# A change to a kernel

A Trainium2 kernel in Tile for eight cores. Each change is traced through the code before it is run; then its result is given, and at the end why.

## The inputs

From the reference program:

~~~python
kernel_name = 'mk_conv_preact_d2_conv_nhwc768_r2_94e408'
~~~

The reference program's inputs, by name, type and shape, before any split over the cores:

~~~text
x: bfloat16 [4, 32, 32, 384]
L0_conv_in_proj_w: bfloat16 [384, 384]
L0_conv_conv_w: bfloat16 [192, 1, 3, 3]
L0_conv_conv_b: bfloat16 [192]
L0_conv_x_proj_w: bfloat16 [4, 56, 192]
L0_conv_dt_projs_w: bfloat16 [4, 192, 24]
L0_conv_dt_projs_b: bfloat16 [4, 192]
L0_conv_A_logs: bfloat16 [768, 16]
L0_conv_Ds: bfloat16 [768]
L0_conv_out_norm_g: bfloat16 [192]
L0_conv_out_norm_b: bfloat16 [192]
L0_conv_out_proj_w: bfloat16 [384, 192]
L1_conv_w_qkv: bfloat16 [384, 1152]
L1_conv_b_qkv: bfloat16 [1152]
L1_conv_w_proj: bfloat16 [384, 384]
L1_conv_b_proj: bfloat16 [384]
L1_conv_rel_pos_h: bfloat16 [95, 32]
L1_conv_rel_pos_w: bfloat16 [95, 32]
~~~

## The kernel

This version passes the check below. Lines that stand in the diff are not repeated here, as marked.

~~~python
import ml_dtypes
import numpy as np
import concourse.bass as bass
import concourse.tile as tile
from concourse import mybir
from concourse.libnrt import PhysicalAddress, logical_to_physical_core_id
from concourse.replica_groups import get_dma_mask_from_physical
F32 = mybir.dt.float32
BF = mybir.dt.bfloat16
AF = mybir.ActivationFunctionType
ALU = mybir.AluOpType
AX = mybir.AxisListType
PSUM = bass.MemoryType.PSUM
GROUPS = [list(range(8))]
def input_shard_spec():
    return {
        "x": (("core_a", "core_b"), None, None, None),
        "L0_conv_dt_projs_w": (None, "hbm", None),
        "L0_conv_dt_projs_b": (None, "hbm"),
    }
def _np_consts():
    bf = ml_dtypes.bfloat16
    c = {}
    c["ident"] = np.eye(128, dtype=np.float32).astype(bf)
    w = np.zeros((128, 184), np.float32)
    for p in range(128):
        w[p, 88 + p // 16] = 1.0
    c["sel"] = w.astype(bf)
    g = np.zeros((384, 32), np.float32)
    g[np.arange(384), np.arange(384) // 12] = 1.0
    c["grp"] = (g / 12).astype(np.float32).reshape(3, 128, 32).transpose(1, 0, 2).copy()
    c["grpt"] = g.T.copy()
    e = -np.ones((96, 2, 96), np.float32)
    e[np.arange(96), 0, np.arange(96)] = 191.0
    c["cen"] = e.astype(bf)
    c["zero"] = np.zeros((128, 512), np.float32).astype(bf)
    t = np.arange(1024, dtype=np.float32)
    freqs = (1.0 / np.float32(10000.0) ** (np.arange(0, 32, 4, dtype=np.float32)[:8] / np.float32(32))).astype(np.float32)
    f = np.concatenate([(t % 32)[:, None] * freqs[None], np.floor(t / 32)[:, None] * freqs[None]], -1)
    cosf, sinf = np.cos(f), np.sin(f)
    p = np.arange(128) % 32
    sgn = np.where(p % 2 == 0, -1.0, 1.0)[:, None]
    co = cosf[:, p // 2].T
    si = sinf[:, p // 2].T * sgn
    sc = np.float32(32 ** -0.5)
    c["ropeq"] = np.stack([co, si], 1).astype(bf)
    c["ropek"] = np.stack([co * sc, si * sc], 1).astype(bf)
    ks = np.zeros((4, 128, 1024), np.float32)
    tt = np.arange(1024)
    for h in range(4):
        a, b, m = ((h + 1) % 4) * 32, ((h + 2) % 4) * 32, ((h + 3) % 4) * 32
        ks[h, a + tt // 32, tt] = 1.0
        ks[h, b + tt % 32, tt] = 1.0
        ks[h, m, tt] = 1.0
    c["kstat"] = ks.astype(bf)
    return c
def kernel(tc, ins, outs):
    nc = tc.nc
    out = outs[0]
    V, S, G, T, Y = nc.vector, nc.scalar, nc.gpsimd, nc.tensor, nc.sync
    consts = {k: nc.inline_tensor(v, name=f"c_{k}") for k, v in _np_consts().items()}
    pid = nc.partition_id()
    half = pid % 2
    other = (pid + 1) % 2
    from contextlib import ExitStack
    with ExitStack() as es:
        P = es.enter_context(tc.tile_pool(name="pers", bufs=1))
        W = es.enter_context(tc.tile_pool(name="work", bufs=2))
        esC = ExitStack()
        C = esC.enter_context(tc.tile_pool(name="scanp", bufs=1))
        esA = ExitStack()
        A = esA.enter_context(tc.tile_pool(name="pa", bufs=1))
        PS = es.enter_context(tc.tile_pool(name="ps", bufs=1, space=PSUM))
        def big(name):
            return PS.tile([128, 1024], F32, name=name, tag="big", bufs=2)
        def small(name):
            return PS.tile([128, 512], F32, name=name, tag="small", bufs=3)
        def opst(name):
            return PS.tile([128, 512], F32, name=name, tag="ops", bufs=1)
        def mm(o, l, r, start=True, stop=True):
            return T.matmul(o, l, r, start=start, stop=stop)
        xtok = A.tile([128, 8, 384], BF, name="xtok")
        xv = ins["x"][0].rearrange("h w c -> (h w) c").rearrange("(i p) c -> p i c", p=128)
        for i in range(4):
            Y.dma_start(out=xtok[:, 2 * i:2 * i + 2, :], in_=xv[:, 2 * i:2 * i + 2, :])
        ident = P.tile([128, 128], BF, name="ident")
        S.dma_start(out=ident[:], in_=consts["ident"][:])
        grp = P.tile([128, 3, 32], F32, name="grp")
# ... lines 89 to 128 stand in the diff
        G.memset(mhalf[:], -0.5)
        def group_stats(bs):
            mv = W.tile([128, 3, 2], F32, name="mv")
            for i in range(3):
                V.bn_aggr(mv[:, i, :], bs[:, i, :, :])
            m2 = W.tile([128, 3, 1], F32, name="m2")
            V.tensor_tensor(m2[:], mv[:, :, 0:1], mv[:, :, 0:1], ALU.mult)
            V.tensor_tensor(mv[:, :, 1:2], mv[:, :, 1:2], m2[:], ALU.add)
            gp = opst("gp")
            for i in range(3):
                mm(gp[0:32, 0:2], grp[:, i, :], mv[:, i, :], start=(i == 0), stop=(i == 2))
            gs = W.tile([32, 4], F32, name="gs")
            V.tensor_copy(gs[:, 0:2], gp[0:32, 0:2])
            V.tensor_tensor(gs[:, 2:3], gs[:, 0:1], gs[:, 0:1], ALU.mult)
            V.scalar_tensor_tensor(gs[:, 3:4], gs[:, 1:2], 1e-5, gs[:, 2:3], ALU.add, ALU.subtract)
            G.tensor_tensor(gs[:, 1:2], gs[:, 3:4], mhalf[0:32, 0:1], ALU.pow)
            V.scalar_tensor_tensor(gs[:, 2:3], gs[:, 0:1], -1.0, gs[:, 1:2], ALU.mult, ALU.mult)
            gb = opst("gb")
            for i in range(3):
                mm(gb[:, 2 * i:2 * i + 2], grpt[:, i * 128:(i + 1) * 128], gs[:, 1:3])
            rs = W.tile([128, 3, 2], F32, name="rs")
            V.tensor_copy(rs[:], gb[:, 0:6].rearrange("p (a b) -> p a b", a=3))
            return rs
        xT = P.tile([128, 3, 1024], BF, name="xT")
        bs0 = W.tile([128, 3, 2, 6], F32, name="bs")
        for n in range(2):
            for c in range(3):
                pt = small("xps")
                for i in range(4):
# ... lines 158 to 187 stand in the diff
            mm(pt[0:24, k * 96:(k + 1) * 96], dtw[:, k, :], ident[0:96, 0:96])
        V.tensor_copy(dtT[:], pt[0:24, 0:384].rearrange("p (k d) -> p k d", k=4))
        MT = A.tile([96, 2, 4, 96], BF, name="MT")
        for s in range(2):
            pt = small("mt")
# ... lines 193 to 260 stand in the diff
        ropeq = P.tile([128, 2, 512], BF, name="ropeq")
        ropek = P.tile([128, 2, 1024], BF, name="ropek")
        kext = P.tile([128, 12, 1024], BF, name="kext")
# ... lines 264 to 298 stand in the diff
        onec = P.tile([96, 1], BF, name="onec")
        G.memset(onec[:], 1.0)
# ... lines 301 to 306 stand in the diff
                S.copy(ws[:, :, 0:1], wv[:, :, 1:2])
                S.copy(ws[:, :, 1:2], wv[:, :, 0:1])
                yield
            pt = small("relt")
            mm(pt[:, 0:47], relp[0:47, 0, :, :].rearrange("p a b -> p (a b)"), ident[0:47, 0:47])
            mm(pt[:, 64:127], relp[0:63, 1, :, :].rearrange("p a b -> p (a b)"), ident[0:63, 0:63])
            S.copy(rt[:, 0:47], pt[:, 0:47])
            S.copy(rt[:, 64:127], pt[:, 64:127])
            yield
            for hh in range(4):
                r = slice(32 * hh, 32 * hh + 32)
                for dst, n, o, blk in ((bdh, 16, 31, (hh + 1) % 4), (bdw, 32, 64 + 31, (hh + 2) % 4)):
                    b = rt[r, o:o + 1]
                    S.copy(dst[r, :, blk, :], bass.AP(b.tensor, b.offset, [b.ap[0], [1, n], [-1, 32]]))
                yield
            pt = small("bpv_ps")
            for i in range(3):
# ... lines 324 to 359 stand in the diff
        WB = es.enter_context(tc.tile_pool(name="wb", bufs=2, reuse_waits="tile"))
        yy = B.tile([96, 1024], BF, name="yy")
        yo = B.tile([96, 1024], BF, name="yo")
        S.copy(yy[:, 0:512], yps[0:96, 0:512])
        V.tensor_copy(yy[:, 512:1024], yps[0:96, 512:1024])
        with tc.collective(replica_groups=GROUPS, shared_outs=[yo[:]], sems=1) as cc:
            for arm in tc.SwitchCoreId([mybir.EngineType.Pool], n=128):
                l = arm.logical
                d = logical_to_physical_core_id(l ^ 1, arm.node_id_4, trn_type="TRN2")
                pa = PhysicalAddress.from_phys(d)
                mask = get_dma_mask_from_physical(arm.pa.phys, d)
# ... lines 371 to 377 stand in the diff
        ycp, yg = [], B.tile([96, 2, 1024], BF, name="yg")
        yc = B.tile([96, 2, 1024], BF, name="yc")
        sq = B.tile([96, 2, 1024], BF, name="sq")
        for n in range(2):
            pt = big(f"yc{n}")
            for s in range(2):
                for s2 in range(2):
                    mm(pt[0:96, H2[s]], cen[:, (s + s2) % 2, :], ys[s2][:, H2[n]], start=(s2 == 0), stop=(s2 == 1))
            for s in range(2):
                S.activation(sq[:, s, H2[n]], pt[0:96, H2[s]], AF.Square, scale=1.0 / 192)
            for s in range(2):
                V.tensor_tensor(yc[:, s, H2[n]], pt[0:96, H2[s]], gsz[:, s, H2[n]], ALU.mult)
        for n in range(2):
            vp = small("vp")
            for i in range(4):
                for s in range(2):
                    c0 = n * 512 + i * 128
                    mm(vp[:, i:i + 1], sq[:, s, c0:c0 + 128], onec[:], start=(s == 0), stop=(s == 1))
            rstd = W.tile([128, 4], F32, name="rstd")
            V.tensor_scalar(rstd[:], vp[:, 0:4], 1.0 / 192, 1e-5, ALU.mult, ALU.add)
            rstb = W.tile([128, 4], BF, name="rstb")
            G.tensor_tensor(rstb[:], rstd[:], mhalf[:, 0:4], ALU.pow)
            rp = opst("rp")
            for i in range(4):
                mm(rp[0:96, i * 128:(i + 1) * 128], rstb[:, i:i + 1].broadcast_to([128, 96]), ident[:])
            for s in range(2):
                V.tensor_tensor(yg[:, s, H2[n]], yc[:, s, H2[n]], rp[0:96, :], ALU.mult)
            for i in range(3):
                pt = small("x1p")
                mm(pt[:], ident[:], xT[:, i, H2[n]], start=True, stop=False)
                for s in range(2):
                    mm(pt[:], woT[:, s, i * 128:(i + 1) * 128], bsz[:, s, H2[n]], start=False, stop=False)
                for s in range(2):
                    mm(pt[:], woT[:, s, i * 128:(i + 1) * 128], yg[:, s, H2[n]], start=False, stop=(s == 1))
                V.bn_stats(bs1[:, i, n, :], pt[:])
                S.copy(x1[:, i, H2[n]], pt[:])
        G.tensor_copy(x1q[:], x1[:, :, bass.ds(half * 512, 512)])
        rs1 = group_stats(bs1)
        x2 = B.tile([128, 3, 1024], BF, name="x2")
        x2q = B.tile([128, 3, 512], BF, name="x2q")
        for i in range(3):
            V.tensor_scalar(x2q[:, i, :], x1q[:, i, :], rs1[:, i, 0:1], rs1[:, i, 1:2], ALU.mult, ALU.add)
        for n in range(2):
            for i in range(3):
                if n == 0:
                    V.tensor_scalar(x2[:, i, H2[n]], x1[:, i, H2[n]], rs1[:, i, 0:1], rs1[:, i, 1:2], ALU.mult, ALU.add)
                else:
                    S.activation(x2[:, i, H2[n]], x1[:, i, H2[n]], AF.Identity, scale=rs1[:, i, 0:1], bias=rs1[:, i, 1:2])
        def qkv_group(g):
            add = V if g == 0 else G
            prod = []
            for a, wt in ((0, wq), (1, wqs)):
                pt = small("qps")
                for i in range(3):
                    mm(pt[:], wt[:, i, g * 128:(g + 1) * 128], x2q[:, i, :], start=(i == 0), stop=(i == 2))
                m_ = WB.tile([128, 512], BF, name=f"qm{a}")
                V.scalar_tensor_tensor(m_[:], pt[:], bq[:, a, g:g + 1], ropeq[:, a, :], ALU.add, ALU.mult)
                prod.append(m_)
                yield
            qst = WB.tile([128, 3, 512], BF, name="qst")
            qr = qst[:, 0, :]
            add.tensor_tensor(qr, prod[0][:], prod[1][:], ALU.add)
            prod = []
            for a, wt in ((0, wq), (1, wqs)):
                m_ = WB.tile([128, 1024], BF, name=f"km{a}")
                for n in range(2):
                    pt = small("kps")
                    for i in range(3):
                        mm(pt[:], wt[:, i, 384 + g * 128:384 + (g + 1) * 128], x2[:, i, H2[n]], start=(i == 0), stop=(i == 2))
                    V.scalar_tensor_tensor(m_[:, H2[n]], pt[:], bq[:, a, 3 + g:4 + g], ropek[:, a, H2[n]], ALU.add, ALU.mult)
                    yield
                prod.append(m_)
            kr = WB.tile([128, 1024], BF, name="kr")
            add.tensor_tensor(kr[:], prod[0][:], prod[1][:], ALU.add)
            rh = small("rh")
            for h in range(16):
                mm(rh[:, h * 32:(h + 1) * 32], bdh[:, h, :, :].rearrange("p a b -> p (a b)"), qst[:, 0, h * 32:(h + 1) * 32])
            S.copy(qst[:, 1, :], rh[:])
            yield
            rw = small("rw")
            qv = qst[:, 0, :].rearrange("p (h w) -> p w h", w=32)
            for w in range(32):
                mm(rw[:, w * 16:(w + 1) * 16], bdw[:, w, :, :].rearrange("p a b -> p (a b)"), qv[:, w, :])
            S.copy(qst[:, 2, :].rearrange("p (h w) -> p w h", w=32), rw[:].rearrange("p (w h) -> p w h", h=16))
            for hh in range(4):
                r = slice(32 * hh, 32 * hh + 32)
                Y.dma_start(out=qext[r, 4 * g + hh, :], in_=qst[r, 0, :])
                Y.dma_start(out=kext[r, 4 * g + hh, :], in_=kr[r, :])
            for hh in range(4):
                r = slice(32 * hh, 32 * hh + 32)
                Y.dma_start(out=qext[r, 4 * g + (hh + 3) % 4, :], in_=qst[r, 1, :])
                Y.dma_start(out=qext[r, 4 * g + (hh + 2) % 4, :], in_=qst[r, 2, :])
            yield
        for _ in qkv_group(0):
            pass
        for tk in range(8):
            pt = small("vps")
            for i in range(3):
                mm(pt[:, 0:384], x2[:, i, tk * 128:(tk + 1) * 128], wq[:, i, 768:1152], start=(i == 0), stop=(i == 2))
            S.copy(vext[:, tk, :, 0:32], pt[:, 0:384].rearrange("p (h d) -> p h d", h=12))
        CH = [(0, 1), (2, 3)]
        steps = [(c, hd) for c in range(len(CH)) for hd in range(12)]
        every = [B.tile([128, 8, 2, 384], BF, name=f"every{c}") for c in range(len(CH))]
        osu = [B.tile([128, 2, 12, 33], F32, name=f"osu{c}") for c in range(len(CH))]
        fin = [B.tile([128, 2, 384], BF, name=f"fin{c}") for c in range(len(CH))]
        for e in every:
            G.memset(e[:], 0.0)
        mxs, prs = {}, {}
        def row_max(s, i):
            c, hd = steps[s]
            qt = CH[c][i]
            pt = big("sqk")
            for u in range(2):
                mm(pt[:, u * 512:(u + 1) * 512], qext[:, hd, qt * 128:(qt + 1) * 128], kext[:, hd, u * 512:(u + 1) * 512])
            mx = WB.tile([128, 1], BF, name="mx", bufs=6)
            V.tensor_reduce(mx[:], pt[:], AX.X, ALU.max, negate=True)
            mr = 32 * ((hd + 3) % 4)
            Y.dma_start(out=qext[mr:mr + 1, hd, qt * 128:(qt + 1) * 128], in_=mx[:])
        def expo(s, j):
            c, hd = steps[s]
            q0 = CH[c][0] * 128
            if j == 0:
                prs[s] = WB.tile([128, 8, 256], BF, name="pr", bufs=3)
            pt = small("sps")
            for u in range(2):
                kt = 2 * j + u
                mm(pt[:, u * 256:(u + 1) * 256], kext[:, hd, kt * 128:(kt + 1) * 128], qext[:, hd, q0:q0 + 256])
            S.activation(prs[s][:, 2 * j:2 * j + 2, :], pt[:].rearrange("p (a b) -> p a b", a=2), AF.Exp)
        ops_t = {}
        def pv(s, i):
            c, hd = steps[s]
            if i == 0:
                ops_t[s] = opst("ops")
            for kt in range(8):
                mm(ops_t[s][:, i * 33:(i + 1) * 33], prs[s][:, kt, i * 128:(i + 1) * 128], vext[:, kt, hd, :], start=(kt == 0), stop=(kt == 7))
            if i == 1:
                S.copy(osu[c][:, :, hd, :], ops_t[s][:, 0:66].rearrange("p (a b) -> p a b", a=2))
        ov = out.rearrange("b h w c -> (b h w) c").rearrange("(r a p) c -> p r a c", r=8, p=128)
        def finish(c):
            rc = WB.tile([128, 24, 1], F32, name="rc")
            ou = osu[c][:].rearrange("p a h d -> p (a h) d")
            V.reciprocal(rc[:], ou[:, :, 32:33])
            osb = WB.tile([128, 2, 384], BF, name="osb")
            for a in range(2):
# ... lines 522 to 528 stand in the diff
                V.tensor_copy(oT[:], pt[:, 0:384])
                fp = small("fp")
                mm(fp[:, 0:384], one1[:], bpv[:], start=True, stop=False)
                for i in range(3):
                    mm(fp[:, i * 128:(i + 1) * 128], x1q[:, i, qt * 128:(qt + 1) * 128], ident[:], start=False, stop=False)
                for i in range(3):
                    mm(fp[:, 0:384], oT[:, i * 128:(i + 1) * 128], wp[:, i, :], start=False, stop=(i == 2))
                S.copy(fin[c][:, a, :], fp[:, 0:384])
                yield
            with tc.collective(replica_groups=GROUPS, shared_outs=[every[c][:]], sems=1, stream=f"gather{c}") as cc:
                for arm in tc.SwitchCoreId([mybir.EngineType.Pool], n=128):
                    l = arm.logical
                    r = l % 8
                    phys = [logical_to_physical_core_id(l - r + i, arm.node_id_4, trn_type="TRN2") for i in range(8)]
                    if r:
                        pa = PhysicalAddress.from_phys(phys[0])
                        mask = get_dma_mask_from_physical(arm.pa.phys, phys[0])
                        cc.remote_dma(every[c][:, r, :, :], fin[c][:], remote_sem=cc.sems[0], pid=pa.pnc, routing_id=pa.rid, dma_engine_mask=mask)
                    else:
                        cc.wait_entry_barrier(synchronizes=[every[c][:]])
                        n = sum(bin(get_dma_mask_from_physical(phys[i], phys[0])).count("1") for i in range(1, 8))
                        cc.wait_inc(cc.sems[0], n, acquire=[every[c][:]])
            a0, a1 = CH[c][0], CH[c][-1] + 1
            qs = (G, G) if c == 0 else (Y, S)
            qs[0].dma_start(out=ov[:, 0, a0:a1, :], in_=fin[c][:])
            for r in range(1, 8):
                qs[r % 2].dma_start(out=ov[:, r, a0:a1, :], in_=every[c][:, r, :, :])
# ... lines 556 to 561 stand in the diff
                    row_max(s + 2, i)
                if 0 <= s < NS:
                    expo(s, 2 * i)
                    expo(s, 2 * i + 1)
                if s >= 1:
                    pv(s - 1, i)
                for it in side:
                    next(it, None)
            if s in (1, 5):
                for _ in side[0]:
                    pass
# ... lines 573 to 577 stand in the diff
~~~

## The check

Each version is built for the chip and then run in the instruction-level simulator with its race detector on. The run must end, and the outputs must be finite and agree with the reference within bounds. A version can fail by a data race, a semaphore race, a deadlock, NaN or inf, wrong values, a read of memory that it has not written, or a refusal by the build. The simulator fills memory that was never written with NaN and refuses most reads of bytes that still belong to an earlier tile. Tile gives a tile its slot at its first write; tiles of one tag take their slots in the order in which the code first writes them, while other ready work may be reordered; a deadlock over slots is found when the kernel is built.

## Change 1, to the kernel above

~~~diff
--- before.py
+++ after.py
@@ -89,40 +89,41 @@
         S.dma_start(out=grp[:], in_=consts["grp"][:])
         grpt = P.tile([32, 384], F32, name="grpt")
         S.dma_start(out=grpt[:], in_=consts["grpt"][:])
-        w1 = A.tile([96, 4, 384], BF, name="w1")
-        wi = ins["L0_conv_in_proj_w"]
-        Y.dma_start(out=w1[:, 0, :], in_=wi[bass.ds(half * 96, 96), :])
-        Y.dma_start(out=w1[:, 1, :], in_=wi[bass.ds(other * 96, 96), :])
-        Y.dma_start(out=w1[:, 2, :], in_=wi[bass.ds(half * 96 + 192, 96), :])
-        Y.dma_start(out=w1[:, 3, :], in_=wi[bass.ds(other * 96 + 192, 96), :])
+        w1 = A.tile([96, 2, 2, 384], BF, name="w1")
+        wi = ins["L0_conv_in_proj_w"].rearrange("(g h p) c -> h p g c", g=2, h=2)
         cw = A.tile([96, 2, 9], BF, name="cw")
         cwv = ins["L0_conv_conv_w"].rearrange("d a y x -> d (a y x)")
         vecs = P.tile([96, 3, 2], BF, name="vecs")
         xpw = A.tile([112, 2, 2, 96], BF, name="xpw")
-        xpv = ins["L0_conv_x_proj_w"].rearrange("k c d -> (k c) d")
+        xpv = ins["L0_conv_x_proj_w"].rearrange("k c d -> (k c) d").rearrange("(q m) d -> m q d", q=2)
         xpd = A.tile([24, 2, 4, 96], BF, name="xpd")
-        wo = A.tile([128, 3, 2, 96], BF, name="wo")
+        wo = C.tile([128, 3, 2, 96], BF, name="wo")
         wov = ins["L0_conv_out_proj_w"].rearrange("(i p) d -> p i d", p=128)
-        for s, hv in ((0, half), (1, other)):
+        hs = ((0, half), (1, other))
+        def vec_load(q, nm):
+            for s, hv in hs:
+                Y.dma_start(out=vecs[:, q, s:s + 1], in_=ins[nm].rearrange("(d o) -> d o", o=1)[bass.ds(hv * 96, 96), :])
+        for s, hv in hs:
+            Y.dma_start(out=w1[:, s, :, :], in_=wi[bass.ds(hv, 1), :, :, :])
+        for s, hv in hs:
             Y.dma_start(out=cw[:, s, :], in_=cwv[bass.ds(hv * 96, 96), :])
-            for q, nm in enumerate(("L0_conv_conv_b", "L0_conv_out_norm_g", "L0_conv_out_norm_b")):
-                Y.dma_start(out=vecs[:, q, s:s + 1], in_=ins[nm].rearrange("(d o) -> d o", o=1)[bass.ds(hv * 96, 96), :])
-            for q in range(2):
-                S.dma_start(out=xpw[:, q, s, :], in_=xpv[q * 112:(q + 1) * 112, bass.ds(hv * 96, 96)])
-            for k in range(4):
-                S.dma_start(out=xpd[:, s, k, :], in_=ins["L0_conv_x_proj_w"][k, 0:24, bass.ds(hv * 96, 96)])
-            Y.dma_start(out=wo[:, :, s, :], in_=wov[:, :, bass.ds(hv * 96, 96)])
         dtw = A.tile([96, 4, 24], BF, name="dtw")
         Y.dma_start(out=dtw[:], in_=ins["L0_conv_dt_projs_w"].rearrange("k d r -> d k r"))
+        for s, hv in hs:
+            Y.dma_start(out=xpd[:, s, :, :], in_=ins["L0_conv_x_proj_w"].rearrange("k c d -> c k d")[0:24, :, bass.ds(hv * 96, 96)])
+        for s, hv in hs:
+            Y.dma_start(out=xpw[:, :, s, :], in_=xpv[:, :, bass.ds(hv * 96, 96)])
+        vec_load(0, "L0_conv_conv_b")
         dtb = A.tile([96, 4], BF, name="dtb")
         Y.dma_start(out=dtb[:], in_=ins["L0_conv_dt_projs_b"].rearrange("k d -> d k"))
-        alog = A.tile([48, 128], BF, name="alog")
-        av = ins["L0_conv_A_logs"].rearrange("r n -> (r n)").rearrange("(k h j p) -> h k j p", k=4, h=2, j=12)
-        for k in range(4):
-            Y.dma_start(out=alog[12 * k:12 * k + 12, :], in_=av[bass.ds(half, 1), k, :, :])
+        alog = A.tile([12, 4, 128], BF, name="alog")
+        av = ins["L0_conv_A_logs"].rearrange("r n -> (r n)").rearrange("(k h j p) -> h j k p", k=4, h=2, j=12)
+        Y.dma_start(out=alog[:], in_=av[bass.ds(half, 1), :, :, :])
         dsk = A.tile([96, 4], BF, name="dsk")
         dsv = ins["L0_conv_Ds"].rearrange("(k d) -> d k", k=4)
         Y.dma_start(out=dsk[:], in_=dsv[bass.ds(half * 96, 96), :])
+        for s, hv in hs:
+            Y.dma_start(out=wo[:, :, s, :], in_=wov[:, :, bass.ds(hv * 96, 96)])
         sel = P.tile([128, 184], BF, name="sel")
         S.dma_start(out=sel[:], in_=consts["sel"][:])
         mhalf = P.tile([128, 8], F32, name="mhalf")
@@ -158,30 +159,27 @@
                     mm(pt[:, i * 128:(i + 1) * 128], xtok[:, 4 * n + i, c * 128:(c + 1) * 128], ident[:])
                 V.bn_stats(bs0[:, c, n, :], pt[:])
                 S.copy(xT[:, c, n * 512:(n + 1) * 512], pt[:])
-        xn = A.tile([128, 3, 1024], BF, name="xn")
+        H2 = (slice(0, 512), slice(512, 1024))
+        xn = C.tile([128, 3, 1024], BF, name="xn")
+        def warm(n, src):
+            for _ in range(n):
+                pt = small("warm")
+                mm(pt[:], ident[:], src)
+        warm(10, xT[:, 2, H2[1]])
         rs0 = group_stats(bs0)
-        for i in range(3):
-            V.tensor_scalar(xn[:, i, :], xT[:, i, :], rs0[:, i, 0:1], rs0[:, i, 1:2], ALU.mult, ALU.add)
-        w1T = A.tile([128, 3, 4, 96], BF, name="w1T")
+        for n in range(2):
+            for i in range(3):
+                V.tensor_scalar(xn[:, i, H2[n]], xT[:, i, H2[n]], rs0[:, i, 0:1], rs0[:, i, 1:2], ALU.mult, ALU.add)
+        w1T = C.tile([128, 3, 2, 2, 96], BF, name="w1T")
         for c in range(3):
             pt = small("w1t")
             for g in range(4):
-                mm(pt[:, g * 96:(g + 1) * 96], w1[:, g, c * 128:(c + 1) * 128], ident[0:96, 0:96])
-            V.tensor_copy(w1T[:, c, :, :], pt[:, 0:384].rearrange("p (a b) -> p a b", a=4))
+                mm(pt[:, g * 96:(g + 1) * 96], w1[:, g // 2, g % 2, c * 128:(c + 1) * 128], ident[0:96, 0:96])
+            V.tensor_copy(w1T[:, c, :, :, :], pt[:, 0:384].rearrange("p (a b c) -> p a b c", a=2, b=2))
         dg = A.tile([96, 2, 9, 96], BF, name="dg")
         for s in range(2):
-            V.tensor_tensor(dg[:, s, :, :], ident[0:96, 0:96].unsqueeze(1).broadcast_to([96, 9, 96]),
+            G.tensor_tensor(dg[:, s, :, :], ident[0:96, 0:96].unsqueeze(1).broadcast_to([96, 9, 96]),
                             cw[:, s, :].unsqueeze(2).broadcast_to([96, 9, 96]), ALU.mult)
-        xpB = A.tile([96, 2, 4, 8, 16], BF, name="xpB")
-        xpC = A.tile([96, 2, 4, 8, 16], BF, name="xpC")
-        for s in range(2):
-            pt = small("xpt")
-            for q in range(2):
-                mm(pt[0:96, q * 112:(q + 1) * 112], xpw[:, q, s, :], ident[0:112, 0:112])
-            pv = pt[0:96, 0:224].rearrange("p (k c) -> p k c", k=4)
-            for k in range(4):
-                V.tensor_copy(xpB[:, s, k, :, :], pv[:, k, 24:40].unsqueeze(1).broadcast_to([96, 8, 16]))
-                V.tensor_copy(xpC[:, s, k, :, :], pv[:, k, 40:56].unsqueeze(1).broadcast_to([96, 8, 16]))
         dtT = A.tile([24, 4, 96], BF, name="dtT")
         pt = small("dtt")
         for k in range(4):
@@ -193,68 +191,82 @@
             for k in range(4):
                 mm(pt[0:96, k * 96:(k + 1) * 96], xpd[:, s, k, :], dtT[:, k, :])
             V.tensor_copy(MT[:, s, :, :], pt[0:96, 0:384].rearrange("p (k d) -> p k d", k=4))
-        woT = P.tile([96, 2, 384], BF, name="woT")
+        xpB = C.tile([96, 2, 4, 8, 16], BF, name="xpB")
+        xpC = C.tile([96, 2, 4, 8, 16], BF, name="xpC")
         for s in range(2):
-            pt = small("wot")
-            for i in range(3):
-                mm(pt[0:96, i * 128:(i + 1) * 128], wo[:, i, s, :], ident[:])
-            V.tensor_copy(woT[:, s, :], pt[0:96, 0:384])
+            pt = small("xpt")
+            for q in range(2):
+                mm(pt[0:96, q * 112:(q + 1) * 112], xpw[:, q, s, :], ident[0:112, 0:112])
+            pv = pt[0:96, 0:224].rearrange("p (k c) -> p k c", k=4)
+            V.tensor_copy(xpB[:, s, :, :, :], pv[:, :, 24:40].unsqueeze(2).broadcast_to([96, 4, 8, 16]))
+            V.tensor_copy(xpC[:, s, :, :, :], pv[:, :, 40:56].unsqueeze(2).broadcast_to([96, 4, 8, 16]))
         Acol = C.tile([128, 48], F32, name="Acol")
         pt = small("alt")
-        mm(pt[:, 0:48], alog[:], ident[0:48, 0:48])
+        for k in range(4):
+            mm(pt[:, 12 * k:12 * k + 12], alog[:, k, :], ident[0:12, 0:12])
         V.tensor_scalar(Acol[:], pt[:, 0:48], 80.0, None, ALU.min)
         dsum = A.tile([96, 1], F32, name="dsum")
         V.tensor_reduce(dsum[:], dsk[:], AX.X, ALU.add)
         dsd = C.tile([96, 96], BF, name="dsd")
         V.tensor_scalar(dsd[:], ident[0:96, 0:96], dsum[:, 0:1], None, ALU.mult)
+        woT = P.tile([96, 2, 384], BF, name="woT")
         pad = A.tile([96, 2, 34, 34], BF, name="pad")
         G.memset(pad[:], 0.0)
-        sz = A.tile([96, 2, 1024], BF, name="sz")
+        xc = C.tile([96, 2, 1024], BF, name="xc")
+        xcc = C.tile([96, 2, 1024], BF, name="xcc")
         gsz = P.tile([96, 2, 1024], BF, name="gsz")
         bsz = P.tile([96, 2, 1024], BF, name="bsz")
-        xc = C.tile([96, 2, 1024], BF, name="xc")
-        for g in range(4):
-            pt = big(f"ip{g}")
-            for n in range(2):
-                for c in range(3):
-                    mm(pt[0:96, n * 512:(n + 1) * 512], w1T[:, c, g, :], xn[:, c, n * 512:(n + 1) * 512], start=(c == 0), stop=(c == 2))
-            if g < 2:
-                V.tensor_copy(pad[:, g, 1:33, 1:33], pt[0:96, :].rearrange("p (h w) -> p h w", h=32))
-            else:
-                S.activation(sz[:, g - 2, :], pt[0:96, :], AF.Silu)
-        for s in range(2):
-            pt = big(f"cv{s}")
-            for n in range(2):
-                for tp in range(9):
-                    dy, dx = tp // 3, tp % 3
-                    mm(pt[0:96, n * 512:(n + 1) * 512], dg[:, s, tp, :], pad[:, s, 16 * n + dy:16 * n + dy + 16, dx:dx + 32], start=(tp == 0), stop=(tp == 8))
-            S.activation(xc[:, s, :], pt[0:96, :], AF.Silu, bias=vecs[:, 0, s:s + 1])
-        xcc = C.tile([96, 2, 1024], BF, name="xcc")
-        for s in range(2):
-            V.tensor_copy(xcc[:, s, :].rearrange("p (w h) -> p w h", w=32), xc[:, s, :].rearrange("p (h w) -> p w h", w=32))
         delta = C.tile([96, 4, 1024], BF, name="delta")
         du = C.tile([96, 4, 1024], BF, name="du")
         Br = C.tile([128, 4, 1024], BF, name="Br")
         Cr = C.tile([128, 4, 1024], BF, name="Cr")
-        for k in range(4):
+        def in_proj(s, g, n):
+            pt = small(f"ip{g}")
+            for c in range(3):
+                mm(pt[0:96, :], w1T[:, c, s, g, :], xn[:, c, H2[n]], start=(c == 0), stop=(c == 2))
+            return pt
+        def bc_rep(k, which, eng):
             src = xc if k % 2 == 0 else xcc
-            pt = big(f"dt{k}")
+            wt, dst = ((xpB, Br), (xpC, Cr))[which]
+            pt = big(f"bc{k}")
             for n in range(2):
                 for s in range(2):
-                    mm(pt[0:96, n * 512:(n + 1) * 512], MT[:, s, k, :], src[:, s, n * 512:(n + 1) * 512], start=(s == 0), stop=(s == 1))
-            S.activation(delta[:, k, :], pt[0:96, :], AF.Softplus, bias=dtb[:, k:k + 1])
-            V.tensor_tensor(du[:, k, :], delta[:, k, :], src[:, 0, :], ALU.mult)
-            for wt, dst in ((xpB, Br), (xpC, Cr)):
-                pt = big(f"bc{k}")
+                    mm(pt[:, H2[n]], wt[:, s, k, :, :].rearrange("p a b -> p (a b)"), src[:, s, H2[n]], start=(s == 0), stop=(s == 1))
+            if eng is S:
+                S.copy(dst[:, k, :], pt[:])
+            else:
+                V.tensor_copy(dst[:, k, :], pt[:])
+        with tc.manual_schedule(engines={mybir.EngineType.Activation}):
+            for s in range(2):
+                for n in range(2):
+                    pt = in_proj(s, 0, n)
+                    dst = pad[:, s, 1 + 16 * n:17 + 16 * n, 1:33]
+                    sv = pt[0:96, :].rearrange("p (h w) -> p h w", h=16)
+                    if s == 0:
+                        V.tensor_copy(dst, sv)
+                    else:
+                        S.copy(dst, sv)
+            for s in range(2):
+                for n in range(2):
+                    pt = small(f"cv{s}")
+                    for tp in range(9):
+                        dy, dx = tp // 3, tp % 3
+                        mm(pt[0:96, :], dg[:, s, tp, :], pad[:, s, 16 * n + dy:16 * n + dy + 16, dx:dx + 32], start=(tp == 0), stop=(tp == 8))
+                    S.activation(xc[:, s, H2[n]], pt[0:96, :], AF.Silu, bias=vecs[:, 0, s:s + 1])
+                V.tensor_copy(xcc[:, s, :].rearrange("p (w h) -> p w h", w=32), xc[:, s, :].rearrange("p (h w) -> p w h", w=32))
+            for k in (0, 2, 1, 3):
+                src = xc if k % 2 == 0 else xcc
+                pt = big(f"dt{k}")
                 for n in range(2):
                     for s in range(2):
-                        mm(pt[:, n * 512:(n + 1) * 512], wt[:, s, k, :, :].rearrange("p a b -> p (a b)"), src[:, s, n * 512:(n + 1) * 512], start=(s == 0), stop=(s == 1))
-                V.tensor_copy(dst[:, k, :], pt[:])
-        S.activation(Acol[:], Acol[:], AF.Exp)
-        V.tensor_scalar(Acol[:], Acol[:], -1.0, None, ALU.mult)
-        for s in range(2):
-            G.tensor_scalar(gsz[:, s, :], sz[:, s, :], vecs[:, 1, s:s + 1], 1.0 / 192, ALU.mult, ALU.mult)
-            G.tensor_scalar(bsz[:, s, :], sz[:, s, :], vecs[:, 2, s:s + 1], None, ALU.mult)
+                        mm(pt[0:96, H2[n]], MT[:, s, k, :], src[:, s, H2[n]], start=(s == 0), stop=(s == 1))
+                S.activation(delta[:, k, :], pt[0:96, :], AF.Softplus, bias=dtb[:, k:k + 1])
+                V.tensor_tensor(du[:, k, :], delta[:, k, :], src[:, 0, :], ALU.mult)
+                if k == 0:
+                    bc_rep(0, 0, V)
+                    bc_rep(0, 1, V)
+            S.activation(Acol[:], Acol[:], AF.Exp)
+            V.tensor_scalar(Acol[:], Acol[:], -1.0, None, ALU.mult)
         wq = P.tile([128, 3, 1152], BF, name="wq")
         bq = P.tile([128, 2, 6], BF, name="bq")
         wp = P.tile([128, 3, 384], BF, name="wp")
@@ -264,35 +276,55 @@
         relp = P.tile([64, 2, 4, 32], BF, name="relp")
         bvc = P.tile([128, 3], BF, name="bvc")
         bpr = P.tile([1, 384], BF, name="bpr")
-        wqv = ins["L1_conv_w_qkv"].rearrange("(i p) m -> p i m", p=128)
-        S.dma_start(out=wq[:], in_=wqv)
-        S.dma_start(out=wp[:], in_=ins["L1_conv_w_proj"].rearrange("(i p) m -> p i m", p=128))
-        bqv = ins["L1_conv_b_qkv"]
-        S.dma_start(out=bq[:, 0, :], in_=bqv[0:768].rearrange("(i p) -> p i", p=128))
-        for two in range(2):
-            S.dma_start(out=bq[two:128:2, 1, :], in_=bqv[0:768].rearrange("(i p t) -> t p i", p=64, t=2)[1 - two])
-        S.dma_start(out=bvc[:], in_=bqv[768:1152].rearrange("(i p) -> p i", p=128))
-        S.dma_start(out=bpr[:], in_=ins["L1_conv_b_proj"].rearrange("(o c) -> o c", o=1))
-        S.dma_start(out=ropeq[:], in_=consts["ropeq"][:, :, bass.ds(half * 512, 512)])
-        S.dma_start(out=ropek[:], in_=consts["ropek"][:])
-        for r in range(4):
-            S.dma_start(out=relp[0:47, 0, r, :], in_=ins["L1_conv_rel_pos_h"][bass.ds(half * 16, 47), :])
-            S.dma_start(out=relp[0:63, 1, r, :], in_=ins["L1_conv_rel_pos_w"][0:63, :])
-        for hd in range(12):
-            Y.dma_start(out=kext[:, hd, :], in_=consts["kstat"][hd % 4])
         qext = P.tile([128, 12, 512], BF, name="qext")
         vext = P.tile([128, 8, 12, 33], BF, name="vext")
         bdh = P.tile([128, 16, 4, 32], BF, name="bdh")
         bdw = P.tile([128, 32, 4, 32], BF, name="bdw")
         wqs = P.tile([128, 3, 768], BF, name="wqs")
         cen = P.tile([96, 2, 96], BF, name="cen")
-        S.dma_start(out=cen[:], in_=consts["cen"][:])
-        for hd in range(12):
-            Y.dma_start(out=qext[:, hd, :], in_=consts["zero"][:])
-        for i in range(4):
-            Y.dma_start(out=bdh[:, 4 * i:4 * i + 4, :, :].rearrange("p a b c -> p (a b c)"), in_=consts["zero"][:])
-        for i in range(8):
-            Y.dma_start(out=bdw[:, 4 * i:4 * i + 4, :, :].rearrange("p a b c -> p (a b c)"), in_=consts["zero"][:])
+        def const_loads():
+            D = Y.dma_start
+            bqv = ins["L1_conv_b_qkv"]
+            vec_load(1, "L0_conv_out_norm_g")
+            vec_load(2, "L0_conv_out_norm_b")
+            yield
+            D(out=cen[:], in_=consts["cen"][:])
+            D(out=wp[:], in_=ins["L1_conv_w_proj"].rearrange("(i p) m -> p i m", p=128))
+            yield
+            for i in range(3):
+                D(out=wq[:, i, :], in_=ins["L1_conv_w_qkv"][i * 128:(i + 1) * 128, :])
+                yield
+            D(out=bq[:, 0, :], in_=bqv[0:768].rearrange("(i p) -> p i", p=128))
+            for two in range(2):
+                D(out=bq[two:128:2, 1, :], in_=bqv[0:768].rearrange("(i p t) -> t p i", p=64, t=2)[1 - two])
+            yield
+            D(out=bvc[:], in_=bqv[768:1152].rearrange("(i p) -> p i", p=128))
+            D(out=bpr[:], in_=ins["L1_conv_b_proj"].rearrange("(o c) -> o c", o=1))
+            yield
+            for r in range(4):
+                D(out=relp[0:47, 0, r, :], in_=ins["L1_conv_rel_pos_h"][bass.ds(half * 16, 47), :])
+                D(out=relp[0:63, 1, r, :], in_=ins["L1_conv_rel_pos_w"][0:63, :])
+                if r % 2:
+                    yield
+            for i in range(3):
+                for b in range(4):
+                    src = consts["zero"][:]
+                    dst = (bdh if i == 0 else bdw)[:, (0 if i < 2 else 16) + 4 * b:(0 if i < 2 else 16) + 4 * b + 4, :, :]
+                    D(out=dst.rearrange("p a b c -> p (a b c)"), in_=src)
+                    if b % 2:
+                        yield
+            D(out=ropeq[:], in_=consts["ropeq"][:, :, bass.ds(half * 512, 512)])
+            yield
+            for a in range(2):
+                D(out=ropek[:, a, :], in_=consts["ropek"][:, a, :])
+                yield
+            for hd in range(12):
+                D(out=kext[:, hd, :], in_=consts["kstat"][hd % 4])
+                yield
+                if hd % 2:
+                    D(out=qext[:, hd - 1, :], in_=consts["zero"][:])
+                    D(out=qext[:, hd, :], in_=consts["zero"][:])
+                    yield
         G.memset(vext[:, :, :, 32:33], 1.0)
         one1 = P.tile([1, 128], BF, name="one1")
         G.memset(one1[:], 1.0)
@@ -301,6 +333,27 @@
         bpv = P.tile([1, 384], BF, name="bpv")
         rt = P.tile([128, 128], BF, name="rt")
         def side_work():
+            for g in range(3):
+                for w in range(2):
+                    bc_rep(g + 1, w, S)
+                    yield
+                if g == 0:
+                    for s in range(2):
+                        pt = small("wot")
+                        for i in range(3):
+                            mm(pt[0:96, i * 128:(i + 1) * 128], wo[:, i, s, :], ident[:])
+                        S.copy(woT[:, s, :], pt[0:96, 0:384])
+                        yield
+            for s in range(2):
+                for n in range(2):
+                    pt = in_proj(s, 1, n)
+                    S.activation(sz[:, s, H2[n]], pt[0:96, :], AF.Silu)
+            yield
+            for s in range(2):
+                S.activation(gsz[:, s, :], sz[:, s, :], AF.Identity, scale=gcol[:, s:s + 1])
+                yield
+                S.activation(bsz[:, s, :], sz[:, s, :], AF.Identity, scale=gcol[:, 2 + s:3 + s])
+                yield
             for i in range(3):
                 wv = wq[:, i, 0:768].rearrange("p (m t) -> p m t", t=2)
                 ws = wqs[:, i, :].rearrange("p (m t) -> p m t", t=2)
@@ -324,36 +377,57 @@
                 mm(pt[0:1, 0:384], bvc[:, i:i + 1], wp[:, i, :], start=(i == 0), stop=(i == 2))
             V.tensor_tensor(bpv[:], pt[0:1, 0:384], bpr[:], ALU.add)
             yield
-        side = side_work()
+        sz = C.tile([96, 2, 1024], BF, name="sz")
+        gcol = C.tile([96, 4], F32, name="gcol")
+        yps = big("yps")
+        for n in range(2):
+            mm(yps[0:96, H2[n]], dsd[:], xc[:, 0, H2[n]], start=True, stop=False)
         esA.close()
         esW = ExitStack()
         WA = esW.enter_context(tc.tile_pool(name="wa", bufs=3, reuse_waits="tile"))
-        yps = big("yps")
-        for n in range(2):
-            mm(yps[0:96, n * 512:(n + 1) * 512], dsd[:], xc[:, 0, n * 512:(n + 1) * 512], start=True, stop=False)
-        for k in range(4):
-            for j in range(12):
-                it = k * 12 + j
-                if it >= 4 and it % 3 == 0:
-                    next(side, None)
+        side, loads = side_work(), const_loads()
+        E = mybir.EngineType
+        hts = {}
+        def reduce_n(it):
+            k, j = it // 12, it % 12
+            h = hts.pop(it)
+            hc = WA.tile([128, 1024], BF, name="hc", bufs=3)
+            (G if it % 4 == 2 else V).tensor_tensor(hc[:], h[:], Cr[:, k, :], ALU.mult)
+            hv = hc[:].rearrange("p (h w) -> p h w", h=32) if k % 2 == 0 else hc[:].rearrange("p (w h) -> p h w", h=32)
+            for n in range(2):
+                mm(yps[0:96, H2[n]], sel[:, 88 - 8 * j:184 - 8 * j], hv[:, 16 * n:16 * n + 16, :], start=False, stop=(it == 47))
+        with tc.manual_schedule(engines={E.Activation, E.DVE, E.PE, E.SP}):
+            for it in range(48):
+                k, j = it // 12, it % 12
                 dtr = WA.tile([128, 1024], BF, name="dtr", bufs=4)
                 dur = WA.tile([128, 1024], BF, name="dur", bufs=4)
                 Y.dma_start(out=dtr[:], in_=delta[8 * j:8 * j + 8, k:k + 1, :].broadcast_to([8, 16, 1024]))
                 Y.dma_start(out=dur[:], in_=du[8 * j:8 * j + 8, k:k + 1, :].broadcast_to([8, 16, 1024]))
+                if it >= 4:
+                    next(loads, None)
                 dA = WA.tile([128, 1024], F32, name="dA", bufs=3)
                 S.activation(dA[:], dtr[:], AF.Exp, scale=Acol[:, it:it + 1])
+                if it >= 4:
+                    next(side, None)
+                    if it == 5:
+                        for s in range(2):
+                            G.tensor_scalar(gcol[:, s:s + 1], vecs[:, 1, s:s + 1], 1.0 / 192, None, ALU.mult)
+                            G.tensor_copy(gcol[:, 2 + s:3 + s], vecs[:, 2, s:s + 1])
                 db = WA.tile([128, 1024], BF, name="db", bufs=3)
-                G.tensor_tensor(db[:], dur[:], Br[:, k, :], ALU.mult)
+                (V if it < 2 else G).tensor_tensor(db[:], dur[:], Br[:, k, :], ALU.mult)
                 h = WA.tile([128, 1024], BF, name="h", bufs=3)
+                hts[it] = h
                 if k < 2:
                     V.tensor_tensor_scan(h[:], dA[:], db[:], 0.0, ALU.mult, ALU.add)
                 else:
                     V.tensor_tensor_scan(h[:, ::-1], dA[:, ::-1], db[:, ::-1], 0.0, ALU.mult, ALU.add)
-                hc = WA.tile([128, 1024], BF, name="hc", bufs=3)
-                (G if it % 5 == 4 else V).tensor_tensor(hc[:], h[:], Cr[:, k, :], ALU.mult)
-                hv = hc[:].rearrange("p (h w) -> p h w", h=32) if k % 2 == 0 else hc[:].rearrange("p (w h) -> p h w", h=32)
-                for n in range(2):
-                    mm(yps[0:96, n * 512:(n + 1) * 512], sel[:, 88 - 8 * j:184 - 8 * j], hv[:, 16 * n:16 * n + 16, :], start=False, stop=(it == 47))
+                if it:
+                    reduce_n(it - 1)
+            reduce_n(47)
+            for _ in side:
+                pass
+            for _ in loads:
+                pass
         esW.close()
         esC.close()
         B = es.enter_context(tc.tile_pool(name="pb", bufs=1, reuse_waits="tile"))
@@ -371,7 +445,6 @@
                 cc.remote_dma(yo[:], yy[:], remote_sem=cc.sems[0], pid=pa.pnc, routing_id=pa.rid, dma_engine_mask=mask)
                 cc.wait_inc(cc.sems[0], bin(mask).count("1"), acquire=[yo[:]])
         ys = (yy, yo)
-        H2 = (slice(0, 512), slice(512, 1024))
         x1 = B.tile([128, 3, 1024], BF, name="x1")
         x1q = B.tile([128, 3, 512], BF, name="x1q")
         bs1 = W.tile([128, 3, 2, 6], F32, name="bs")
@@ -522,7 +595,7 @@
                 V.tensor_tensor(osb[:, a, :].rearrange("p (h d) -> p h d", h=12), osu[c][:, a, :, 0:32], rc[:, 12 * a:12 * a + 12, :].broadcast_to([128, 12, 32]), ALU.mult)
             yield
             for a, qt in enumerate(CH[c]):
-                pt = opst("oT")
+                pt = small("oT")
                 for i in range(3):
                     mm(pt[:, i * 128:(i + 1) * 128], osb[:, a, i * 128:(i + 1) * 128], ident[:])
                 oT = WB.tile([128, 384], BF, name="oTs")
@@ -556,6 +629,8 @@
             yield
         NS = len(steps)
         side = [qkv_group(1)]
+        man = tc.manual_schedule(engines={E.Activation, E.DVE, E.PE})
+        man.__enter__()
         for s in range(-2, NS + 1):
             for i in range(2):
                 if s + 2 < NS:
@@ -573,5 +648,6 @@
                 side = [qkv_group(2)] if s == 1 else []
             if s == 12:
                 side = [finish(0)]
+        man.__exit__(None, None, None)
         for _ in finish(1):
             pass
~~~

### Trace

1. The diff, in order.
- Loads: `w1` becomes `[96, 2, 2, 384]`, `alog` becomes `[12, 4, 128]`. `wo` moves to pool C. Loads of `xpw`, `xpd` and `cw` are merged or reordered on SP, and `vec_load` fills one `vecs` plane per call.
- Norm: `xn` and `w1T` move to C, ten `warm` tiles use tag "small", and `dg` goes to GpSimd.
- `xpB`/`xpC` are built with one copy per s and live in C. Four matmuls now feed `Acol`. The `woT` fill leaves this place.
- In-projection and convolution use "small" halves. `bc_rep` uses "big". ACT is put under `manual_schedule`.
- Constant loads become the generator `const_loads`. `side_work` gains Br/Cr for k=1..3, `woT`, `sz`, `gsz` and `bsz`.
- Scan loop: ACT, DVE, PE and SP are in manual order, and `reduce_n` trails by one trip.
- `H2` moves up. `oT` goes from tag "ops" to "small". The attention loop puts ACT, DVE and PE in manual order.

2. Indices of the loads. `"(g h p) c -> h p g c"` with 384 rows gives row 192g+96h+p. `wi[bass.ds(hv, 1), :, :, :]` is [1, 96, 2, 384] into [96, 2, 384], 73,728 elements each. The removed `alog` load also had a leading 1 against a tile slice without it. Transposes read `w1[:, g // 2, g % 2, ...]`, so column block g is (s, projection), and `w1T[:, c, s, g, :]` in `in_proj` agrees. `xpv` "(q m) d -> m q d" gives m=112, matching `xpw[:, :, s, :]`. `xpd` takes [24, 4, 96] from "c k d". These indices are right.

3. `alog`: j is on 12 partitions. `mm(pt[:, 12 * k:12 * k + 12], alog[:, k, :], ident[0:12, 0:12])` puts column 12k+j in place, and `Acol[:, it]` with it=12k+j reads it. Four `start=True` matmuls share a bank. The Trainium skill's PSUM page says such a start clears bits, not data; nothing accumulates here, so the columns stand.

4. `xpB`: `pv[:, :, 24:40].unsqueeze(2).broadcast_to([96, 4, 8, 16])` matches `xpB[:, s]` of [96, 4, 8, 16]. `dg` on GpSimd has SBUF operands only, which is legal.

5. Does anything read a tile of pool A after `esA.close()`? The late generator reads `xpB`, `xpC`, `xc`, `xcc`, `w1T`, `xn`, `wo`, `sz` and `gcol` (all C) and `ident`, `wq` and others (P). `MT`, `pad`, `dg` and `dtb` are read only in the first manual block. The moves to C cover exactly the late reads.

6. Space during the scan, per partition. P: 96,892 bytes, led by kext 24,576, qext 12,288 and bdw 8,192. C: wo 1152, xn 6144, w1T 2304, xpB and xpC 4096, Acol and dsd 384, xc and xcc 8192, delta, du, Br and Cr 32,768, sz 4096, gcol 16, totalling 59,152. WA: dtr and dur 16,384, dA 12,288, db, h and hc 18,432, totalling 47,104. The sum is 203,148, plus about 1 KiB for W and some padding. The usable space is about 208 KiB, so more than 8 KiB remain.

7. Are late-loaded constants written, in code order, before they are read? `next(loads, None)` starts at it=4: trip 4 loads vecs planes 1 and 2; trip 5 cen and wp; 6 to 8 wq; 9 bq; 10 bvc and bpr; 11 and 12 relp; 13 to 18 the zeros of bdh and bdw; 19 ropeq; 20 and 21 ropek; 22 to 39 kext and qext. That is 36 yields, ending at trip 39. Side: trips 4 and 5 Br and Cr for k=1; 6 and 7 woT; 8 to 11 k=2 and 3; 12 the four Silu; 13 to 16 gsz and bsz; 17 to 19 wqs; 20 relt; 21 to 24 the bdh and bdw blocks; 25 bpv. Each read follows its load: wqs at 17 after 8, relt at 20 after 12, bdh at 21 after 18. The zero slices cover bdh 0 to 15 and bdw 0 to 31. Br for k=1 is first read at it=12, k=2 at 24, k=3 at 36, after trips 5, 9 and 11.

8. `gcol`: written on GpSimd at it=5, after vecs planes 1 and 2 were loaded at trip 4, and read at trip 13. It holds g/192 and b in fp32; `gsz` is sz·g/192 as in the removed `tensor_scalar` and `bsz` is sz·b. The values agree.

9. Can pinned order deadlock over slots? PSUM: big 2×2 banks, small 3, ops 1, exactly 8. `yps` holds one big slot throughout. Each side `bc` tile fills the other and is emptied by `S.copy` inside the same call, before the next `bc`. Slots come from a free pool, so `yps` need not be waited for. Side small tiles are all emptied in the step that fills them.

10. SBUF slots, trip by trip. h has 3: `h(3)` needs `h(0)`, whose reader `reduce_n(0)` is emitted in trip 1. hc(it-1) needs hc(it-4), read by PE in an earlier trip. dtr(it) needs Exp(it-4) and dur(it) needs db(it-4), both emitted earlier; SP loads between them wait for no later instruction. At it=46 and 47, and at the final `reduce_n(47)`, the same distances hold. Every wait points backward in code order, so pinned DVE, ACT, PE and SP streams contain no cycle; GpSimd, left free, also finds code order available.

11. Reduction with `it % 4 == 2` on GpSimd: its operands are SBUF tiles and its result is read by PE through Tile's dependencies. `stop=(it == 47)` uses the function's argument, so the last matmul closes the group. `start=True` for both banks precedes the loop.

12. First manual block: ACT order is the s=1 pad copies, Silu s=0 then s=1, Softplus k=0, 2, 1, 3, then Exp. Small has 3 slots; the fourth `ip` tile waits on the s=0 DVE copy, which does not depend on ACT. Convolution rows 16n+dy up to 33 are covered by the memset and both halves. `xcc` is produced before k=1.

13. Attention order: would a held "ops" slot meet another tile? `ops_t[s]` takes its slot at i=0 and is emptied at i=1, with `next(it, None)` between. Under pinned PE an `opst("oT")` there would wait for a copy behind it; the diff has `pt = small("oT")`, so only "small" tiles appear and each is copied out before the next yield. qkv groups 1 and 2 are drained at s=1 and 5, before `row_max` for hd 4 and 8 at s=2 and 6.

14. The collective of `finish(0)` now lies inside the manual block, but its arms are on Pool, which is not pinned. `warm` tiles are written and never read, so nothing undefined leaves them.

15. Forecast: no fault follows from the printed lines. The riskiest new access is the side generator's `bc` tile beside the long-lived `yps` under pinned PE and ACT; the `S.copy(dst[:, k, :], pt[:])` in the same `bc_rep` call frees it before the next. Remaining doubt lies in the builder's treatment of manual order. A pass is expected.

Verdict before the run: it passes the check (chance of passing: 82 in 100).

### Result

The version passed the check.

## Why change 1 passed

A near version deadlocked:

~~~text
concourse.bass_interp.DeadlockException: Deadlock detected!
Tile oT_2798 (needed by I-2799, InstMatmult from kernel.py::81) is waiting for a slot of tag 'ops' of pool 'ps' (bufs=1); all of that tag's slots are held by ops_2789.
If the tiles on a line above must be live at the same time, raise bufs= for their tag or give some of them another tag.
Core 0, ins I-2800, InstMatmult from kernel.py::81 deadlocked waiting for instruction I-2799, InstMatmult from kernel.py::81 to start in instruction I-2800
Core 0, ins I-2801, InstMatmult from kernel.py::81 deadlocked waiting for instruction I-2800, InstMatmult from kernel.py::81 to start in instruction I-2801
[cut]
~~~

From that version to this one:

~~~diff
--- before.py
+++ after.py
@@ -596,5 +596,5 @@
             yield
             for a, qt in enumerate(CH[c]):
-                pt = opst("oT")
+                pt = small("oT")
                 for i in range(3):
                     mm(pt[:, i * 128:(i + 1) * 128], osb[:, a, i * 128:(i + 1) * 128], ident[:])
~~~

The place most likely to break is hunks 8 to 10 of the diff, where the attention loop pins PE by `man = tc.manual_schedule(engines={E.Activation, E.DVE, E.PE})`. `opst` has one slot of tag "ops". `pv(s, 0)` takes it, and it is freed only after `S.copy(osu[c]...)` at i=1; `next(it, None)` runs between.

`finish(0)` becomes the side at the end of s=12. Its steps are: s=13 i=0, `osb`; s=13 i=1, first `oT`, after `pv(12, 1)` has emptied the slot; s=14 i=0, second `oT`, while `pv(13, 0)` holds the slot.

With `opst("oT")`, that first matmul waits for a copy that needs `pv(13, 1)`, which stands behind it on pinned PE. The near version's message fits: `oT_2798` waits for tag 'ops', held by `ops_2789` (the eight numbers between 2789 and 2798 match the eight matmuls of `pv(13, 0)`), and I-2800 waits for I-2799 to start. The only differing line is `pt = small("oT")`. In "small" each `oT` is copied by `V.tensor_copy(oT[:], pt[:, 0:384])` before `fp` is written.

The old kernel had `opst("oT")` too, but PE was not pinned, so `pv`'s second half could run first. The slot rules are stated in the check; that `manual_schedule` keeps PE in code order is read from its name.

The trace in hindsight. Step 13 decided the case: it found the held "ops" slot, the pinned PE and the line that avoids the cycle, without working out the trip (s=14, i=0). Step 15 ranked another place riskiest, the `bc` tile beside `yps`; the near run puts the sharp edge at `oT`. Recounts agree: 96,892 + 59,152 + 47,104 = 203,148 bytes, 36 load yields ending at trip 39, side work ending at trip 25, and 4 + 3 + 1 = 8 PSUM banks. The result settles the doubt of step 15 about "the builder's treatment of manual order", for this build and simulator; a run on the chip is not run.

To carry over. When a change pins an engine's order around a generator stepped between two halves of a loop body, check at each step which single-slot tags the unfinished half holds, and whether the generator's first write needs one whose release stands later on the pinned engine.
